# A change to a kernel

A Trainium2 kernel in raw Bass. Each change is traced through the code before it is run; then its result is given, and at the end why.

## The inputs

From the reference program:

~~~python
kernel_name = 'mk_metaformer_d1_conv_nchw384_r4_bbacc4'
~~~

The reference program's inputs, by name, type and shape:

~~~text
x: float32 [4, 96, 56, 56]
L0_conv_xl: float32 [1]
L0_conv_qkv_w: float32 [288, 96]
L0_conv_proj_w: float32 [96, 96]
L0_conv_proj_b: float32 [96]
L0_ffn_gate_w: float32 [96, 4]
L0_ffn_gate_b: float32 [4]
L0_ffn_w1: float32 [4, 96, 384]
L0_ffn_b1: float32 [4, 384]
L0_ffn_w2: float32 [4, 384, 96]
L0_ffn_b2: float32 [4, 96]
~~~

## The kernel

This version passes the check below. Parts that the changes do not touch are left out, as marked.

~~~python
from contextlib import ExitStack
import numpy as np
import concourse.bass as bass
from concourse import mybir
F32 = mybir.dt.float32
F16 = mybir.dt.float16
I32 = mybir.dt.int32
ALU = mybir.AluOpType
ACT = mybir.ActivationFunctionType
AX = mybir.AxisListType
B, C, H, W = 4, 96, 56, 56
SP = 8
G = H // SP
GP = G + 2
N = G * G
K9 = 3 * GP
CELL = SP * SP
PT = 2 * CELL
T = (N + 1) // 2
TR = G
PAIRS = (G + 1) // 2
TU = 4
UT = TU * PT
UNITS = (T + TU - 1) // TU
IMG = H * W
TOK = B * IMG
HEADS = 8
HD = C // HEADS
HALF = 64
ZONE = 32
GROUPS = HEADS * ZONE // 128
E = 4
HID = 4 * C
CH = HID // 128
CB = C + 1
# ... lines 36 to 38 left out
AW = GP * GP + GP
CE = C + E
XC = CE + 2
# ... lines 42 to 46 left out
NORMAL = {0: 2, 4: 3, 9: 4, 10: 5, 12: 6}
SLOTS = (UNITS - 1) * E + 1
ALL = B * SLOTS
def tokens_of(t):
    return min(PT, IMG - t * PT)
def tiles(u):
    return range(u * TU, min(T, u * TU + TU))
def unit_tokens(u):
    return min(UT, IMG - u * UT)
def row_tiles(k):
    return range(k * TR, min(T, k * TR + TR))
def pieces(t):
    rows = [n // G for n in (2 * t, 2 * t + 1)]
# ... lines 60 to 66 left out
def whole(i):
    return i < 3 or (i % SLOTS == SLOTS - 1 and i < ALL - SLOTS) or (i % SLOTS == 0)
def halved(i):
    return sum(not whole(k) for k in range(i + 1))
def constants():
    p = np.arange(128)
    centre = np.zeros((128, C))
    centre[0:C] = np.eye(C) - 1.0 / C
    onehot = (p[:, None] // CELL == np.arange(2)[None]).astype(np.float64)
    zone = (p[:, None] // ZONE == np.arange(4)[None]).astype(np.float64)
    order = np.tile(np.arange(E)[None], (128, 1))
    table = np.concatenate([np.eye(128), centre, onehot, zone, order], axis=1)
    inner = np.zeros((GP, GP))
    inner[1:-1, 1:-1] = 1.0
    row = np.concatenate([inner.reshape(-1), np.zeros(AW - GP * GP)])[None]
    cells = ((np.arange(IMG) // CELL) % G)[None, :] == np.arange(G)[:, None]
# ... lines 83 to 92 stand in the diff
        def sem(name):
            return ctx.enter_context(nc.semaphore(name))
        tab = sb("tab", [128, table.shape[1]])
        at = [0]
# ... lines 97 to 101 left out
        onehot, zone_of, order = cut(2), cut(4), cut(E)
        ident16 = sb("ident16", [128, 128], F16)
        ones16 = sb("ones16", [128, 128], F16)
        scrap = sb("scrap", [1, 8])
        wqkv_sb = sb("wqkv_sb", [C, 2 * HEADS * ZONE + C])
        wproj_sb = sb("wproj_sb", [CB, CE])
# ... lines 108 to 110 left out
        gate_bb = sb("gate_bb", [128, E])
# ... lines 112 to 124 left out
        rc = sb("rc", [PT, B, T])
        cellw = sb("cellw", [PT, T, 2])
        affr = sb("affr", [PT, PAIRS * (TR * NP + 2 * GP)])
# ... lines 128 to 135 left out
        seedp = sb("seedp", [PT, T])
        sg = sb("sg", [C, NP])
        sfw = sb("sfw", [XR, G, NLOG])
        aff = sb("aff", [PT, PAIRS * TR, K9])
# ... lines 140 to 147 stand in the diff
        qm = sb("qm", [128, GROUPS, 4, HALF])
        kk = sb("kk", [128, GROUPS, N])
        vT = sb("vT", [N, HEADS, HD + 1])
# ... lines 151 to 153 left out
        probT = sb("probT", [N, 4, 128])
        arec = sb("arec", [N, HEADS])
        ao = sb("ao", [N, C])
# ... lines 157 to 164 stand in the diff
        gd = sb("gd", [PT, T, E, 4])
        ga = sb("ga", [PT, T, E])
        ge = sb("ge", [PT, T, E])
        h32 = sb("h32", [128, 3, CH, UT])
        hh = sb("hh", [128, 3, CH, UT], F16)
        hl = sb("hl", [128, 2, CH, UT], F16)
        def super_weight(t):
            return affr[:, t * NP:(t + 1) * NP]
        def scale_affinities(engine, k0, k1):
            wide = affr[:].rearrange("p (k q) -> p k q", k=PAIRS)[:, :, 0:TR * NP].rearrange("p k (j n) -> p k j n", j=TR)
# ... lines 175 to 177 left out
            for p0, p1, last, j0, j1, at in ((0, PT, k1, 0, 3, 0), (0, PT, lower, 4, TR, GP), (0, CELL, k1, 3, 4, 0),
                                             (CELL, PT, lower, 3, 4, GP)):
                ins = engine.tensor_tensor(wide[p0:p1, k0:last, j0:j1, at:at + K9], narrow[p0:p1, k0:last, j0:j1, :],
                                           scale[p0:p1, k0:last, j0:j1].unsqueeze(3).to_broadcast(
                                               [p1 - p0, last - k0, j1 - j0, K9]), ALU.mult)
            return ins
        stage = h32[:].rearrange("p i c n -> p (i c n)")
        w1_st = stage[0:CB, 0:E * HID]
        w2_st = stage[:, E * HID:E * HID + E * CH * C]
        ps = ctx.enter_context(nc.psum_tensor("ps", [128, 8, BANK], F32))
        names = """
# ... lines 189 to 195 stand in the diff
            side_done side_act side_dve z_done hh_ready h_ready hl_ready y_done sum_done
            norm1_step norm2_step deviation_step attn_step gate_step last_unit_step""".split()
# ... lines 198 to 232 stand in the diff
            return 20 if b + 2 < B else 19
        def side_at(b, slot, half):
            entry = (TABLE if b + 2 < B else SHORT).get((slot, half))
            if entry is None or b + entry[0] >= B:
# ... lines 237 to 239 left out
        def read_at(b, slot, half):
            entry = side_at(b, slot, half)
# ... lines 242 to 244 left out
        for b in range(B):
            for slot in range(SLOTS):
                for half in range(2):
                    if read_at(b, slot, half):
                        visits.append((read_at(b, slot, half), SIDE))
        number = {v: n for n, (v, _) in enumerate(visits)}
# ... lines 251 to 255 left out
        def reads_up_to(v):
            return sum(reader_of(u) == reader_of(v) for u, _ in visits[0:number[v] + 1])
# ... lines 258 to 263 left out
        def rows_of(b, u):
            return xt[0:min(PT, unit_tokens(u)), b, tiles(u)[0]:tiles(u)[-1] + 1, :]
# ... lines 266 to 312 left out
        def _(sp):
            def load_tokens(b):
                for part, t0, t1 in (("a", 0, T // 2), ("b", T // 2, T)):
                    sp.dma_start(xt[:, b, t0:t1, :], xtok[:, b, t0:t1, :]).then_inc(S[f"x{part}_in{b}"], 16)
            def load_channels(b):
                sp.dma_start(xch[0:C, 0:IMG], x[:, b * IMG:(b + 1) * IMG]).then_inc(S["xch_in"], 16)
# ... lines 319 to 321 left out
            sp.wait_ge(S["pool_set"], 2)
            sp.dma_start(aoT[C:CB, :], inner).then_inc(S["near_in"], 16)
            load_tokens(2)
            sp.wait_ge(S["side_done"], number[(0, "LOG", 3)] + 1)
            load_channels(1)
# ... lines 327 to 346 stand in the diff
                pool.wait_ge(S["affr_ready"], 2 * b + 2)
                pool.wait_ge(S["aff_hi"], 2 * b)
                pool.wait_ge(S["aff_lo"], b)
                pool.tensor_tensor(affn[:], aff[:, 0:T, :], affs[:, 1, 0:T].unsqueeze(2).to_broadcast([PT, T, K9]),
                                   ALU.mult).then_inc(S["aff_ready"], 2)
            def affinities_low(b):
                pool.wait_ge(S["aff_hi"], 2 * b + 1)
                pool.tensor_tensor(aff16[:, :, ZONE:ZONE + K9], affn[:], aff16[:, :, 0:K9], ALU.subtract
                                   ).then_inc(S["aff_lo"], 1)
            def tokens_low(b, r):
# ... lines 357 to 363 stand in the diff
                pool.wait_ge(S["stats_done"], b)
                rstd = rstd1[:, b, :]
                variance(ps1, st1, momp, 1e-6)
# ... lines 367 to 369 left out
                ps1.mark(pool.tensor_tensor(xt[:, b, :, CE], momp[:, 3, :], rstd, ALU.mult))
                ps1.mark(pool.tensor_tensor(momp[:, 0, :], st1[:, :, 1], st1[:, :, 4], ALU.add))
                ps1.link(pool.tensor_scalar(rc[:, b, :], rstd, float(C) ** -0.5 / (SP * SP), None, ALU.mult))
                ps1.link(pool.tensor_scalar(xt[:, b, :, CE + 1], momp[:, 0, :], -1.0, None, ALU.mult))
                pool.wait_ge(S["tab_in"], 16)
                pool.wait_ge(S["side_done"], number[(b - 1, "SF", 3)] + 1)
                pool.tensor_tensor(cellw[:], rstd.unsqueeze(2).to_broadcast([PT, T, 2]),
                                   onehot.unsqueeze(1).to_broadcast([PT, T, 2]), ALU.mult
                                   ).then_inc(S["cell_ready"], 1)
            def pixel_deviation(b):
                pool.wait_ge(S["pixels_done"], b)
                pool.wait_ge(S["xs_ready"], b * G)
# ... lines 382 to 393 left out
            for b in range(B):
                for slot in range(SLOTS):
                    if slot in NORMAL:
                        tokens_low(b, NORMAL[slot])
                    if b + 1 < B:
# ... lines 399 to 404 left out
                        if slot in (unit_slot(b), unit_slot(b) + 1):
                            tokens_low(b + 1, slot - unit_slot(b))
                    if b + 2 < B and slot == 8:
                        deviation(b + 2)
        @block.scalar
        def _(act):
            for dst, src, name in (
# ... lines 412 to 419 stand in the diff
            act.wait_ge(S["xch_in"], 16)
            for dst, src in ((w1_st[0:C, :], w1), (w1_st[C:CB, :], b1), (w2_st, w2), (b2_st[:], b2)):
                act.dma_start(dst, src).then_inc(S["weights_in"], 16)
            def opened(v):
                act.wait_ge(S["side_done"], number[v] + 1)
                return place(v)
            def split_weights():
                act.wait_ge(S["weights_in"], 64)
                act.activation(w1_hi[:], w1_st, ACT.Copy, scale=WS).then_inc(S["w_hi"], 1)
                act.activation(w2_hi[:].rearrange("p a c -> p (a c)"), w2_st, ACT.Copy, scale=WS
                               ).then_inc(S["w_hi"], 1)
                act.activation(b2_hl[0:1, :], b2_st[:], ACT.Copy, scale=WS).then_inc(S["w_hi"], 1)
            def scale_weights():
                act.activation(w2_f[:].rearrange("p a c -> p (a c)"), w2_st, ACT.Copy, scale=WS
                               ).then_inc(S["w_hi"], 1)
            def cells_summed(b, k):
                bank = opened((b, "SF", k))
                rows = slice(1 + 2 * k, 1 + min(G, 2 * k + 2))
                act.copy(sg[:].rearrange("p (i j) -> p i j", j=GP)[:, rows, 1:G + 1],
                         bank[0:C, 0:G * (rows.stop - rows.start)].rearrange("p (i j) -> p i j", j=G)
                         ).then_inc(S["side_act"], 1)
            def cells_centred(b):
                bank = opened((b, "CEN", 0))
                for i in range(3):
                    ins = act.copy(sfw[0:C, :, i * GP:(i + 1) * GP],
                                   bank[0:C, i * GP:(i + G) * GP].rearrange("p (r j) -> p r j", j=GP))
                ins.then_inc(S["side_act"], 1)
            def affinity_exponentials(b, k):
                t0, t1 = half_tiles(k)
                act.wait_ge(S["shifted"], 2 * b + k + 1)
                act.activation(aff[:, t0:t1, :], aff[:, t0:t1, :], ACT.Exp).then_inc(S["exp_ready"], 1)
            def affinity_tanh():
                t0, t1 = half_tiles(1)
                act.wait_ge(S["shifted"], 4)
                act.activation(aff[:, t0:t1, :], aff[:, t0:t1, :], ACT.Tanh, scale=0.5).then_inc(S["aff_tanh"], 1)
                act.wait_ge(S["aff_tanh"], 1)
                act.activation(affd[:], aff[:, t0:t1, :], ACT.Copy, bias=1.0, scale=-1.0).then_inc(S["aff_tanh"], 1)
# ... lines 457 to 473 stand in the diff
                    :, 1:G + 1, 1:G + 1]).then_inc(S["side_act"], 1)
            def attention_tanh(b):
                act.wait_ge(S["side_dve"], reads_up_to((b, "SCO", 0)))
# ... lines 477 to 479 left out
            def first_attention():
                act.wait_ge(S["side_dve"], reads_up_to((0, "SCO", 0)))
                act.activation(prob[:], prob[:], ACT.Exp, scale=float(HD) ** -0.5).then_inc(S["prob_ready"], 1)
            def probabilities_turned(b):
                bank = opened((b, "PRT", 0))
                act.copy(probT[:].rearrange("n h m -> n (h m)"), bank[0:N, :]).then_inc(S["side_act"], 1)
            def heads_turned(b):
                bank = opened((b, "HET", 0))
                act.copy(aoT[0:C, 0:GP * GP].rearrange("p (i j) -> p i j", j=GP)[:, 1:G + 1, 1:G + 1],
                         bank[0:C, 0:N].rearrange("p (i j) -> p i j", j=G)).then_inc(S["side_act"], 1)
            def projected(b, k):
                rows = project_rows(k)
                bank = opened((b, "PRO", k))
                units = slice(rows[0], rows[-1] + 1)
                act.copy(so[0:ZONE, units, :], bank[0:ZONE, 0:len(rows) * CE].rearrange("p (n c) -> p n c", c=CE)
                         ).then_inc(S["so_hi"], 1)
                act.wait_ge(S["so_hi"], 2 * b + k + 1)
                act.copy(so[ZONE:2 * ZONE, units, :], so[0:ZONE, units, :]).then_inc(S["so_mid"], 1)
            def tokens_high(b, r):
# ... lines 499 to 514 stand in the diff
                    act.wait_ge(S["gate_ready"], b)
                act.activation(ge[:], gl[:, b % 2, :, :], ACT.Exp).then_inc(S["gate_exp"], 1)
            def side_read(v):
                b, kind, k = v
                if kind == "SF":
# ... lines 520 to 527 stand in the diff
                    probabilities_turned(b)
                elif kind == "HET":
# ... lines 530 to 537 stand in the diff
                if i < 3:
                    act.wait_ge(S["weights_set"], 3)
                    act.wait_ge(S["w_hi"], 4)
                elif whole(i - 3):
# ... lines 542 to 545 left out
            def hidden_high(i):
# ... lines 547 to 551 left out
                act.copy(hh[:, i % 3, :, 0:width(i)], h32[:, i % 3, :, 0:width(i)]).then_inc(S["hh_ready"], 1)
            for k in range(4):
                cells_summed(0, k)
            cells_centred(0)
            affinity_exponentials(0, 0)
            split_weights()
# ... lines 558 to 570 stand in the diff
            projected(0, 1)
            for k in range(1, 4):
                cells_summed(1, k)
# ... lines 574 to 580 stand in the diff
            hidden_high(0)
            tokens_high(0, 1)
            hidden_full(1)
            hidden_high(1)
            for i in range(ALL):
                b, slot = divmod(i, SLOTS)
# ... lines 587 to 591 left out
                after = divmod(i + 1, SLOTS) + (0,)
                if i + 1 < ALL and read_at(*after):
                    side_read(read_at(*after))
                if slot in NORMAL:
                    tokens_high(b, NORMAL[slot])
                if b + 1 < B:
                    if i == 0:
                        affinity_tanh()
                    if slot == 5:
                        affinities_high(b + 1)
                    if slot == 6:
# ... lines 603 to 609 stand in the diff
                        gate_exponentials(b + 1)
        @block.vector
        def _(dve):
# ... lines 613 to 615 left out
            def opened(v):
                dve.wait_ge(S["side_done"], number[v] + 1)
                return place(v)
            def per_token(v, n):
                return v.unsqueeze(2).to_broadcast([PT, v.shape[1], n])
            def statistics(b, t0, t1):
# ... lines 622 to 647 left out
            def logits(b, k):
                t0, t1 = logit_tiles(b, k)
# ... lines 650 to 655 left out
                dve.tensor_copy(xt[:, b, t0:t1, C:CE], z[:, :, K9:NLOG]).then_inc(S["side_dve"], 1)
            def affinity_shift(k):
                t0, t1 = half_tiles(k)
                n1.settle()
                n1.link(dve.tensor_reduce(affs[:, 0, t0:t1], aff[:, t0:t1, :], AX.X, ALU.max))
                dve.tensor_tensor(aff[:, t0:t1, :], aff[:, t0:t1, :], per_token(affs[:, 0, t0:t1], K9), ALU.subtract
                                  ).then_inc(S["shifted"], 1)
            def affinity_quotient():
                t0, t1 = half_tiles(1)
# ... lines 665 to 668 left out
            def affinity_sums(b, k):
                t0, t1 = half_tiles(k)
# ... lines 671 to 680 left out
            def affinities_scaled(b):
                dve.wait_ge(S["scale_ready"], 2 * b + 2)
                dve.wait_ge(S["side_done"], number[(b - 1, "SFT", 0)] + 1)
                scale_affinities(dve, 0, PAIRS).then_inc(S["affr_ready"], 2)
            def first_weights(k):
                t0, t1 = half_tiles(k)
# ... lines 687 to 723 left out
            def projected(b, k):
                rows = project_rows(k)
# ... lines 726 to 728 left out
                dve.tensor_tensor(so[2 * ZONE:3 * ZONE, units, :],
                                  bank[0:ZONE, 0:len(rows) * CE].rearrange("p (n c) -> p n c", c=CE),
                                  so[0:ZONE, units, :], ALU.subtract).then_inc(S["side_dve"], 1)
            def add_pixels(b, r):
                bank = opened((b, "PIX", r))
                rows = rows_of(b, r)[:, :, 0:CE]
# ... lines 735 to 737 left out
            def pixel_statistics(b, r):
                dve.wait_ge(S["side_dve"], reads_up_to((b, "PIX", r)))
# ... lines 740 to 756 left out
            def normalise(b, r):
                dve.wait_ge(S["norm_ready"], b + 1)
                if b > 0:
                    dve.wait_ge(S["xhi_ready"], (b - 1) * G + r + 1)
                    dve.wait_ge(S["xlo_ready"], (b - 1) * G + r + 1)
# ... lines 762 to 767 left out
            def gate_logits(b):
                g = gl[:, b % 2, :, :]
                dve.wait_ge(S["norm_ready"], b + 1)
                if b >= 2:
                    dve.wait_ge(S["sum_done"], (b - 1) * SLOTS)
# ... lines 773 to 775 left out
                dve.tensor_tensor(g, g, over_experts(gs[:, 0, :]), ALU.subtract).then_inc(S["gate_shifted"], 1)
# ... lines 777 to 802 left out
            def split_weights(which):
                if which[0] == 0:
                    dve.wait_ge(S["weights_in"], 64)
                    dve.wait_ge(S["w_hi"], 3)
                split = ((w1_hi[:], w1_lo[:], w1_st), (b2_hl[0:1, :], b2_low[:], b2_st[:]),
                         (w2_hi[:].rearrange("p a c -> p (a c)"), w2_lo[:].rearrange("p a c -> p (a c)"), w2_st))
                for n in which:
                    hi, lo, src = split[n]
                    dve.scalar_tensor_tensor(out=lo, in0=src, scalar=WS, in1=hi, op0=ALU.mult, op1=ALU.subtract
                                             ).then_inc(S["weights_set"], 1)
            def side_read(v):
                b, kind, k = v
# ... lines 815 to 838 left out
            def add_expert(i):
# ... lines 840 to 844 left out
                if i > 0:
                    dve.wait_ge(S["sum_done"], i)
# ... lines 847 to 856 left out
                ins.then_inc(S["sum_done"], 1)
            for n, what in enumerate((scrap[:], sg[:], b2_hl[:], affr[:], xch[:, IMG:])):
                dve.memset(what, 0.0).then_inc(S["zeros_set"], 1)
            dve.wait_ge(S["zeros_set"], 5)
# ... lines 861 to 865 left out
            dve.tensor_copy(ident16[:], ident).then_inc(S["ident16_set"], 1)
            dve.wait_ge(S["gatew_done"], 1)
            dve.tensor_copy(gate_c[:], ps[0:C, 0, 0:E]).then_inc(S["gatew_set"], 1)
            dve.wait_ge(S["gatew_set"], 1)
            dve.tensor_copy(sfw[0:C, :, K9:NLOG], gate_c[:].unsqueeze(1).to_broadcast([C, G, E])
                            ).then_inc(S["gatew_set"], 1)
            dve.wait_ge(S["gatew_done"], 2)
            dve.wait_ge(S["small_in"], 64)
            dve.tensor_copy(wproj_sb[:, C:CE], ps[0:CB, 1, 0:E]).then_inc(S["gatew_set"], 1)
# ... lines 875 to 889 left out
            dve.wait_ge(S["pool_set"], 4)
# ... lines 891 to 911 left out
            for i in range(ALL):
                b, slot = divmod(i, SLOTS)
                first, second = read_at(b, slot, 0), read_at(b, slot, 1)
# ... lines 915 to 922 left out
                if b + 1 < B:
# ... lines 924 to 931 left out
                    for v in (first, second):
                        if v and v[1] == "PIX":
                            pixel_statistics(b + 1, v[2])
                    if slot == unit_slot(b):
                        normalise(b + 1, 0)
                        gate_logits(b + 1)
                    if slot == unit_slot(b) + 1:
# ... lines 939 to 941 left out
                    if slot == 24:
                        gate_sums(b + 1)
                        gate_weights(b + 1)
# ... lines 945 to 952 stand in the diff
            def bank(v):
                u = before_in_bank(v)
                if u is not None:
                    pe.wait_ge(S[reader_of(u)], reads_up_to(u))
                return place(v)
            def share(n, part, parts):
                return range(n * part // parts, n * (part + 1) // parts)
            def sum_cells(b, k, part, parts):
                v = (b, "SF", k)
# ... lines 962 to 965 left out
                for j in share(len(row_tiles(k)), part, parts):
# ... lines 967 to 970 left out
                if part == parts - 1:
                    ins.then_inc(S["side_done"], 1)
            def centre_cells(b):
                pe.wait_ge(S["side_act"], reads_up_to((b, "SF", 3)))
                o = bank((b, "CEN", 0))
                pe.matmul(o[0:C, 0:NP], centring, sg[:], start=True, stop=True).then_inc(S["side_done"], 1)
            def logits(b, k, part, parts):
                t0, t1 = logit_tiles(b, k)
                v = (b, "LOG", k)
                if part == 0:
                    if k == 0:
                        pe.wait_ge(S["side_act"], reads_up_to((b, "CEN", 0)))
                        pe.wait_ge(S["xch_in"], 16 * (b + 1))
                    bank(v)
                for t in [t0 + j for j in share(t1 - t0, part, parts)]:
                    for p0, p1, r in pieces(t):
                        ins = pe.matmul(place(v)[p0:p1, (t - t0) * NLOG:(t - t0 + 1) * NLOG], xch[:, t * PT + p0:t * PT + p1],
                                        sfw[:, r, :], start=True, stop=True)
                if part == parts - 1:
                    ins.then_inc(S["side_done"], 1)
            def sum_super(b, part, parts):
                v = (b, "SFT", 0)
                if part == 0:
                    bank(v)
                for t in share(T, part, parts):
                    if t in HALF_T:
                        pe.wait_ge(S["affr_ready"], 2 * b + HALF_T.index(t) + 1)
                    n = tokens_of(t)
                    ins = pe.matmul(place(v)[0:NP, 0:XC], super_weight(t)[0:n, :], xt[0:n, b, t, :], start=(t == 0),
# ... lines 1000 to 1014 stand in the diff
                pe.transpose(o[0:C, 0:NP], sftT[:], ident[0:NP, 0:NP]).then_inc(S["side_done"], 1)
            def queries(b):
                pe.wait_ge(S["side_act"], reads_up_to((b, "SUPT", 0)))
                o = bank((b, "QKV", 0))
                for n in range(2 * GROUPS):
                    pe.matmul(o[:, n * N:(n + 1) * N], wqkv_sb[:, n * 128:(n + 1) * 128], sfn[:], start=True,
                              stop=True)
                pe.matmul(o[0:N, 2 * GROUPS * N:2 * GROUPS * N + C], sfn[:], wqkv_sb[:, 2 * HEADS * ZONE:],
                          start=True, stop=True).then_inc(S["side_done"], 1)
            def scores(b):
                pe.wait_ge(S["side_dve"], reads_up_to((b, "QKV", 0)))
                o = bank((b, "SCO", 0))
# ... lines 1027 to 1030 left out
                ins.then_inc(S["side_done"], 1)
            def turn_probabilities(b):
# ... lines 1033 to 1036 left out
                ins.then_inc(S["side_done"], 1)
            def heads(b):
                pe.wait_ge(S["side_act"], reads_up_to((b, "PRT", 0)))
                o = bank((b, "HEA", 0))
                for h in range(HEADS):
                    g, r = divmod(h, 4)
                    ins = pe.matmul(o[0:N, h * (HD + 1):(h + 1) * (HD + 1)], probT[:, r, g * HALF:g * HALF + N],
                                    vT[:, h, :], start=True, stop=True)
                ins.then_inc(S["side_done"], 1)
            def turn_heads(b):
                pe.wait_ge(S["side_dve"], reads_up_to((b, "HEA", 0)))
                o = bank((b, "HET", 0))
                pe.transpose(o[0:C, 0:N], ao[:], ident[0:N, 0:N]).then_inc(S["side_done"], 1)
            def project(b, k):
                if k == 0:
                    pe.wait_ge(S["side_act"], reads_up_to((b, "HET", 0)))
                o = bank((b, "PRO", k))
                for n, r in enumerate(project_rows(k)):
                    ins = pe.matmul(o[0:ZONE, n * CE:(n + 1) * CE], aoT[:, r * GP:r * GP + ZONE], wproj_sb[:],
# ... lines 1056 to 1062 stand in the diff
                o = bank((b, "PIX", r))
# ... lines 1064 to 1081 stand in the diff
                if kind == "SF":
                    sum_cells(b, k, part, parts)
                elif kind == "CEN":
                    centre_cells(b)
                elif kind == "LOG":
# ... lines 1087 to 1094 stand in the diff
                    queries(b)
                elif kind == "SCO":
                    scores(b)
                elif kind == "PRT":
                    turn_probabilities(b)
                elif kind == "HEA":
                    heads(b)
                elif kind == "HET":
                    turn_heads(b)
                elif kind == "PRO":
# ... lines 1105 to 1126 stand in the diff
                y = ps[:, sum_bank(i), 0:TU * C].rearrange("p (t c) -> p t c", c=C)
                if all_experts(i):
                    parts = [(j * CELL, j) for j in range(E)]
                    bias = b2_hl[:].rearrange("p (t c) -> p t c", c=C)
                else:
                    parts = [(j * PT, e) for j in range(TU)]
                    bias = b2_hl[:, e * C:(e + 1) * C].unsqueeze(1).to_broadcast([128, TU, C])
                if sum_bank(i) == SIDE:
                    pe.wait_ge(S[reader_of(visits[-1][0])], reads_up_to(visits[-1][0]))
                elif i > 0:
                    pe.wait_ge(S["sum_done"], i if sum_bank(i - 1) == Y else i - 1)
                pe.matmul(y, ones16[:], bias, start=True, stop=False, skip_group_check=True)
# ... lines 1139 to 1162 left out
            pe.wait_ge(S["pool_set"], 1)
# ... lines 1164 to 1166 left out
            pe.matmul(ps[0:C, 0, 0:E], centring, gate_st[:], start=True, stop=True).then_inc(S["gatew_done"], 1)
            pe.wait_ge(S["zeros_set"], 5)
            for v, _, part, parts in BEFORE:
                if v == (0, "LOG", 0):
                    pe.wait_ge(S["gatew_set"], 1)
                    pe.matmul(ps[0:CB, 1, 0:E], projx_sb[:], gate_c[:], start=True, stop=True
                              ).then_inc(S["gatew_done"], 1)
                    pe.wait_ge(S["gatew_set"], 2)
                    pe.wait_ge(S["cells_in"], 32)
                    pe.wait_ge(S["ident16_set"], 1)
                if v == (0, "QKV", 0):
                    pe.wait_ge(S["near_in"], 16)
                    pe.wait_ge(S["small_in"], 64)
                    pe.wait_ge(S["gatew_set"], 3)
                    pe.wait_ge(S["pool_set"], 4)
                side(v, part, parts)
                if v[1] in ("SUPT", "PRT", "HEA", "HET"):
                    keep_busy(3)
# ... lines 1185 to 1191 stand in the diff
            for where in (3, 4, 5):
                pe.wait_ge(S[reader_of(last_before_slots(where))], reads_up_to(last_before_slots(where)))
            first_layer(1)
            for v, _, part, parts in BETWEEN:
                side(v, part, parts)
            pe.wait_ge(S[reader_of(last_before_slots(Y))], reads_up_to(last_before_slots(Y)))
            for i in range(ALL):
                b, slot = divmod(i, SLOTS)
# ... lines 1200 to 1206 left out
def kernel(x, L0_conv_xl, L0_conv_qkv_w, L0_conv_proj_w, L0_conv_proj_b, L0_ffn_gate_w, L0_ffn_gate_b, L0_ffn_w1,
           L0_ffn_b1, L0_ffn_w2, L0_ffn_b2):
    import concourse.bacc as bacc
# ... lines 1210 to 1216 stand in the diff
    wqkv = np.concatenate([wqk.reshape(C, -1), wqkv[:, 2].reshape(C, C)], axis=1)
    by_cell = np.asarray(x).reshape(B, C, G, SP, G, SP).transpose(1, 0, 2, 4, 3, 5).reshape(C, B, IMG)
    xtok = np.zeros((B, T * PT, XC), np.float32)
    xtok[:, 0:IMG, 0:C] = by_cell.transpose(1, 2, 0)
    arrays = {
        "x": lay(by_cell.reshape(C, TOK)),
        "xtok": lay(xtok.reshape(B, T, PT, XC).transpose(2, 0, 1, 3)),
        "table": table,
# ... lines 1225 to 1231 stand in the diff
        "projx": lay(np.concatenate([np.asarray(L0_conv_proj_w), np.asarray(L0_conv_proj_b)[:, None]], axis=1)),
        "gate_w": lay(L0_ffn_gate_w),
        "gate_b": lay(L0_ffn_gate_b).reshape(1, E),
        "w1": lay(np.asarray(L0_ffn_w1).transpose(1, 0, 2).reshape(C, E * HID)),
        "b1": lay(L0_ffn_b1).reshape(1, E * HID),
        "w2": lay(np.asarray(L0_ffn_w2).reshape(E, CH, 128, C).transpose(2, 0, 1, 3).reshape(128, E * CH * C)),
        "b2": lay(L0_ffn_b2).reshape(1, E * C),
    }
    nc = bacc.Bacc("TRN2", target_bir_lowering=False, num_devices=1)
    args = [nc.dram_tensor(n, a.shape, mybir.dt.from_np(a.dtype), kind="ExternalInput").ap()
            for n, a in arrays.items()]
    out = nc.dram_tensor("out", [TOK, C], F32, kind="ExternalOutput").ap()
    build(nc, *args, out)
    r = run_bass_kernel_spmd(nc, [arrays], core_ids=[0])
    return r.results[0]["out"].reshape(B, G, G, SP, SP, C).transpose(0, 5, 1, 3, 2, 4).reshape(B, C, H, W)
~~~

## The check

Each version is built for the chip and then run in the instruction-level simulator with its race detector on. The run must end, and the outputs must be finite and agree with the reference within bounds. A version can fail by a data race, a semaphore race, a deadlock, NaN or inf, wrong values, a read of memory that it has not written, or a refusal by the build. The simulator fills memory that was never written with NaN and refuses most reads of bytes that still belong to an earlier tile.

## Change 1, to the kernel above

~~~diff
--- before.py
+++ after.py
@@ -83,10 +83,8 @@
     col = np.tile(np.arange(GP), 3)
     near = np.where(np.abs(col[None] - (np.arange(G) + 1)[:, None]) <= 1, 0.0, NEG)
     near = np.tile(np.concatenate([near, np.zeros((G, E))], axis=1), (1, G))
-    ones = np.tile(np.concatenate([np.ones(IMG), np.zeros(IMG)]), 2)[None]
-    return (table.astype(np.float32), row.astype(np.float32), cells.astype(np.float32), near.astype(np.float32),
-            ones.astype(np.float16))
-def build(nc, x, xtok, table, inner, cells, near, ones, wqkv, wproj, bproj, projx, gate_w, gate_b, w1, b1, w2, b2, out):
+    return (table.astype(np.float32), row.astype(np.float32), cells.astype(np.float32), near.astype(np.float32))
+def build(nc, x, xtok, table, inner, cells, near, wqkv, wproj, bproj, projx, gate_w, gate_b, w1, b1, w2, b2, out):
     with ExitStack() as ctx:
         def sb(name, shape, dt=F32):
             return ctx.enter_context(nc.sbuf_tensor(name, shape, dt))
@@ -140,8 +138,8 @@
         affn = sb("affn", [PT, T, K9])
         affd = sb("affd", [PT, T - HALF_T[1], K9])
         affs = sb("affs", [PT, 3, PAIRS * TR])
-        aff16 = sb("aff16", [PT, T, 3 * ZONE], F16)
-        affT = sb("affT", [3 * ZONE, IMG], F16)
+        aff16 = sb("aff16", [PT, T, 128], F16)
+        affT = sb("affT", [128, T, PT], F16)
         srec = sb("srec", [NP, 2])
         sftT = sb("sftT", [NP, C])
         sfn = sb("sfn", [C, N])
@@ -157,8 +155,8 @@
         aoT = sb("aoT", [CB, AW])
         so = sb("so", [3 * ZONE, G, CE], F16)
         xs = sb("xs", [PT, T, C])
-        x16 = sb("x16", [PT, T, 2, C], F16)
-        xhl = sb("xhl", [CB, 2, 2, IMG], F16)
+        x16 = sb("x16", [PT, T, 2, 128], F16)
+        xhl = sb("xhl", [128, 2, T, 2, PT], F16)
         gl = sb("gl", [PT, 2, T, E])
         gs = sb("gs", [PT, 3, T])
         gw = sb("gw", [PT, T, 3 * 7])
@@ -189,7 +187,7 @@
             tab_in small_in gatew_in weights_in near_in cells_in xa_in0 xa_in1 xa_in2 xa_in3
             xb_in0 xb_in1 xb_in2 xb_in3
             xch_in b2_moved out_stored
-            ones_in zeros_set pool_set ident16_set gatew_done gatew_set w_hi weights_set
+            turned aff_turned zeros_set pool_set ident16_set gatew_done gatew_set w_hi weights_set
             cell_ready stats_done pixels_done shifted exp_ready scale_ready aff_ready affr_ready aff_tanh
             aff_hi aff_lo prob_tanh prob_ready so_hi so_mid norm_ready xs_ready xhi_ready xlo_ready
             gate_shifted gate_exp gate_ready
@@ -198,35 +196,30 @@
         S = {n: sem(n) for n in names}
         Y, SIDE = 6, 7
         IDLE = 2
-        READER = {"SF": "act", "CEN": "act", "LOG": "dve", "SFT": "dve", "AFT": "act", "SUPT": "act", "QKV": "dve",
-                  "SCO": "dve", "PRT": "act", "HEA": "dve", "HET": "act", "PRO": "dve", "PIX": "dve", "TRN": "act"}
+        READER = {"SF": "act", "CEN": "act", "LOG": "dve", "SFT": "dve", "SUPT": "act", "QKV": "dve",
+                  "SCO": "dve", "PRT": "act", "HEA": "dve", "HET": "act", "PRO": "dve", "PIX": "dve"}
         ROTATE = (SIDE, Y, 5, 4, 3)
         first = ([(0, "SF", k) for k in range(4)] + [(0, "CEN", 0)] + [(0, "LOG", k) for k in range(4)]
-                 + [(0, "SFT", 0), (0, "AFT", 0), (0, "SUPT", 0), (0, "AFT", 1), (0, "QKV", 0), (0, "AFT", 2),
-                    (0, "SCO", 0), (0, "AFT", 3), (0, "PRT", 0), (0, "HEA", 0), (0, "HET", 0), (0, "PRO", 0),
-                    (0, "PRO", 1)] + [(0, "PIX", u) for u in range(UNITS)])
+                 + [(0, "SFT", 0), (0, "SUPT", 0), (0, "QKV", 0), (0, "SCO", 0), (0, "PRT", 0), (0, "HEA", 0),
+                    (0, "HET", 0), (0, "PRO", 0), (0, "PRO", 1)] + [(0, "PIX", u) for u in range(UNITS)])
         then = {(0, "QKV", 0): [((1, "SF", 0), 0, 0, 2)], (0, "SCO", 0): [((1, "SF", 0), 0, 1, 2)],
                 (0, "PRO", 1): [((1, "SF", 1), 1, 0, 2)], (0, "PIX", 3): [((1, "SF", 1), 1, 1, 2)],
                 (0, "PIX", 4): [((1, "SF", 2), 0, 0, 1)],
                 (0, "PIX", 6): [((1, "SF", 3), 1, 0, 1), ((1, "CEN", 0), 0, 0, 1), ((1, "LOG", 0), Y, 0, 1),
-                                ((0, "TRN", 0), 3, 0, 1), ((1, "LOG", 1), SIDE, 0, 2)]}
+                                ((1, "LOG", 1), SIDE, 0, 2)]}
         BEFORE = []
         for n, v in enumerate(first):
             BEFORE += [(v, ROTATE[n % 5], 0, 1)] + then.get(v, [])
         BETWEEN = [((1, "LOG", 1), SIDE, 1, 2)]
-        EARLY = {(1, 1): (0, "TRN", 1), (3, 0): (0, "TRN", 2),
-                 (3, 1): (1, "SFT", 0, 0, 4), (4, 0): (1, "SFT", 0, 1, 4), (4, 1): (1, "SFT", 0, 2, 4),
+        EARLY = {(3, 1): (1, "SFT", 0, 0, 4), (4, 0): (1, "SFT", 0, 1, 4), (4, 1): (1, "SFT", 0, 2, 4),
                  (5, 0): (1, "SFT", 0, 3, 4), (5, 1): (1, "SUPT", 0), (6, 0): (1, "QKV", 0), (6, 1): (1, "SCO", 0),
-                 (7, 0): (0, "TRN", 3), (8, 0): (1, "PRT", 0), (8, 1): (1, "HEA", 0), (9, 0): (1, "HET", 0),
-                 (9, 1): (1, "PRO", 0), (10, 0): (1, "PRO", 1), (10, 1): (1, "AFT", 0), (11, 1): (1, "PIX", 0),
-                 (12, 0): (1, "AFT", 1), (12, 1): (1, "PIX", 1), (13, 0): (0, "TRN", 4), (13, 1): (1, "PIX", 2),
-                 (20, 1): (0, "TRN", 6), (22, 1): (1, "TRN", 0)}
-        TABLE = {**EARLY, (14, 0): (1, "AFT", 2), (14, 1): (1, "PIX", 3), (15, 0): (2, "SF", 0), (15, 1): (1, "PIX", 4),
-                 (16, 0): (1, "AFT", 3), (16, 1): (1, "PIX", 5), (17, 0): (0, "TRN", 5), (17, 1): (1, "PIX", 6),
-                 (18, 0): (2, "SF", 1), (18, 1): (2, "SF", 2), (19, 0): (2, "SF", 3), (19, 1): (2, "CEN", 0),
-                 (20, 0): (2, "LOG", 0), (21, 0): (2, "LOG", 1), (21, 1): (2, "LOG", 2), (22, 0): (2, "LOG", 3)}
-        SHORT = {**EARLY, (14, 0): (1, "AFT", 2), (14, 1): (1, "PIX", 3), (15, 0): (1, "AFT", 3), (15, 1): (1, "PIX", 4),
-                 (16, 0): (1, "PIX", 5), (16, 1): (1, "PIX", 6), (17, 0): (0, "TRN", 5)}
+                 (8, 0): (1, "PRT", 0), (8, 1): (1, "HEA", 0), (9, 0): (1, "HET", 0),
+                 (9, 1): (1, "PRO", 0), (10, 0): (1, "PRO", 1), (11, 1): (1, "PIX", 0), (12, 1): (1, "PIX", 1),
+                 (13, 1): (1, "PIX", 2), (14, 1): (1, "PIX", 3), (15, 1): (1, "PIX", 4), (16, 1): (1, "PIX", 5)}
+        TABLE = {**EARLY, (12, 0): (2, "SF", 0), (13, 0): (2, "SF", 1), (14, 0): (2, "SF", 2), (15, 0): (2, "SF", 3),
+                 (16, 0): (2, "CEN", 0), (17, 0): (2, "LOG", 0), (17, 1): (1, "PIX", 6), (18, 0): (2, "LOG", 1),
+                 (19, 0): (2, "LOG", 2), (20, 0): (2, "LOG", 3)}
+        SHORT = {**EARLY, (16, 0): (1, "PIX", 6)}
         def pixels_over(b):
             return 17 if b + 2 < B else 16
         def unit_slot(b):
@@ -327,20 +320,51 @@
             load_tokens(3)
             sp.wait_ge(S["weights_set"], 2)
             sp.dma_start(b2_hl[1:2, :], b2_low[:]).then_inc(S["b2_moved"], 16)
+            def turn_tokens(b, u):
+                sp.wait_ge(S["xhi_ready"], b * G + u + 1)
+                sp.wait_ge(S["xlo_ready"], b * G + u + 1)
+                if u == 0 and b >= 2:
+                    sp.wait_ge(S["z_done"], (b - 1) * SLOTS)
+                sp.wait_ge(S["turned"], (b * UNITS + u) * 16)
+                n = min(PT, unit_tokens(u))
+                t0, t1 = tiles(u)[0], tiles(u)[-1] + 1
+                sp.dma_start(xhl[:, b % 2, t0:t1, :, 0:n], x16[0:n, t0:t1, :, :], transpose=True).then_inc(S["turned"], 16)
+            def turn_affinities(b):
+                sp.wait_ge(S["aff_hi"], 2 * b + 2)
+                sp.wait_ge(S["aff_lo"], b + 1)
+                if b > 0:
+                    sp.wait_ge(S["side_done"], number[(b - 1, "PIX", UNITS - 1)] + 1)
+                sp.dma_start(affT[:].rearrange("p t n -> p (t n)"), aff16[:].rearrange("p t n -> p (t n)"),
+                             transpose=True).then_inc(S["aff_turned"], 16)
+            def store(b, u):
+                first, n = b * IMG + u * UT, unit_tokens(u)
+                sp.wait_ge(S["sum_done"], b * SLOTS + min(SLOTS, (u + 1) * E))
+                sp.dma_start(out[first:first + n, :].rearrange("(t p) c -> p t c", p=min(n, PT)),
+                             rows_of(b, u)[:, :, 0:C]).then_inc(S["out_stored"], 16)
+            turn_affinities(0)
+            sp.wait_ge(S["pool_set"], 8)
+            turn_tokens(0, 0)
+            turn_tokens(0, 1)
             for b in range(B):
                 if b + 2 < B:
                     sp.wait_ge(S["side_done"], number[last_logits(b + 1)] + 1)
                     load_channels(b + 2)
-                for u in range(UNITS):
-                    first, n = b * IMG + u * UT, unit_tokens(u)
-                    sp.wait_ge(S["sum_done"], b * SLOTS + min(SLOTS, (u + 1) * E))
-                    sp.dma_start(out[first:first + n, :].rearrange("(t p) c -> p t c", p=min(n, PT)),
-                                 rows_of(b, u)[:, :, 0:C]).then_inc(S["out_stored"], 16)
+                for slot in range(SLOTS):
+                    if slot - 1 in NORMAL:
+                        turn_tokens(b, NORMAL[slot - 1])
+                    if b + 1 < B and slot == 7:
+                        turn_affinities(b + 1)
+                    if slot % E == 0 and slot > 0:
+                        store(b, slot // E - 1)
+                    if b + 1 < B and slot - 1 in (unit_slot(b), unit_slot(b) + 1):
+                        turn_tokens(b + 1, slot - 1 - unit_slot(b))
+                store(b, UNITS - 1)
             sp.wait_ge(S["out_stored"], B * UNITS * 16)
         @block.gpsimd
         def _(pool):
             for n, (what, value) in enumerate((
-                    (ones16[:], 1.0), (aoT[:], 0.0), (vT[:], 1.0), (qm[:], 0.0), (gw[:], 0.0), (aff16[:], 0.0))):
+                    (ones16[:], 1.0), (aoT[:], 0.0), (vT[:], 1.0), (qm[:], 0.0), (gw[:], 0.0), (aff16[:], 0.0),
+                    (x16[:, :, :, C:128], 0.0), (x16[:, :, 0, C:CB], 1.0))):
                 pool.memset(what, value).then_inc(S["pool_set"], 1)
                 pool.wait_ge(S["pool_set"], n + 1)
             def affinity_weights(b):
@@ -357,7 +381,7 @@
                 pool.wait_ge(S["xs_ready"], b * G + r + 1)
                 pool.wait_ge(S["xhi_ready"], b * G + r + 1)
                 rows = slice(tiles(r)[0], tiles(r)[-1] + 1)
-                pool.tensor_tensor(x16[:, rows, 1, :], xs[:, rows, :], x16[:, rows, 0, :], ALU.subtract
+                pool.tensor_tensor(x16[:, rows, 1, 0:C], xs[:, rows, :], x16[:, rows, 0, 0:C], ALU.subtract
                                    ).then_inc(S["xlo_ready"], 1)
             ps1 = Steps(pool, "deviation_step")
             def deviation(b):
@@ -412,8 +436,7 @@
                     (tab[:], table, "tab_in"), (gate_st[:], gate_w, "gatew_in"), (projx_sb[:], projx, "gatew_in"),
                     (sfw[C:XR, :, :].rearrange("p r n -> p (r n)"), near, "cells_in"), (xch[C:XR, 0:IMG], cells, "cells_in"),
                     (wproj_sb[0:C, 0:C], wproj, "small_in"), (wproj_sb[C:CB, 0:C], bproj, "small_in"),
-                    (wqkv_sb[:], wqkv, "small_in"), (gate_bb[:], gate_b.to_broadcast([128, E]), "small_in"),
-                    (xhl[C:CB, :, :, :].rearrange("p i h n -> p (i h n)"), ones, "ones_in")):
+                    (wqkv_sb[:], wqkv, "small_in"), (gate_bb[:], gate_b.to_broadcast([128, E]), "small_in")):
                 act.dma_start(dst, src).then_inc(S[name], 16)
             act.wait_ge(S["zeros_set"], 2)
             act.activation(scrap[:, 2:3], scrap[:, 0:1], ACT.Exp)
@@ -457,17 +480,11 @@
             def affinities_high(b):
                 act.wait_ge(S["aff_ready"], 2 * b + 2)
                 if b > 0:
-                    act.wait_ge(S["side_done"], number[(b - 1, "AFT", 3)] + 1)
+                    act.wait_ge(S["aff_turned"], b * 16)
                 else:
                     act.wait_ge(S["pool_set"], 6)
                 for zone in (0, 2):
                     act.copy(aff16[:, :, zone * ZONE:zone * ZONE + K9], affn[:]).then_inc(S["aff_hi"], 1)
-            def affinities_turned(b, k):
-                bank = opened((b, "AFT", k))
-                first = row_tiles(k)[0] * PT
-                n = min(IMG - first, TR * PT)
-                act.copy(affT[:, first:first + n], bank[0:3 * ZONE, 0:n // 2].bitcast(F16)
-                         ).then_inc(S["side_act"], 1)
             def super_turned(b):
                 bank = opened((b, "SUPT", 0))
                 act.copy(sfn[:].rearrange("p (i j) -> p i j", j=G), bank[0:C, 0:NP].rearrange("p (i j) -> p i j", j=GP)[
@@ -499,16 +516,9 @@
                 act.wait_ge(S["xs_ready"], b * G + r + 1)
                 if b > 0:
                     act.wait_ge(S["xlo_ready"], (b - 1) * G + r + 1)
-                    act.wait_ge(S["side_done"], number[(b - 1, "TRN", r)] + 1)
+                    act.wait_ge(S["turned"], ((b - 1) * UNITS + r + 1) * 16)
                 rows = slice(tiles(r)[0], tiles(r)[-1] + 1)
-                act.copy(x16[:, rows, 0, :], xs[:, rows, :]).then_inc(S["xhi_ready"], 1)
-            def tokens_turned(b, r):
-                bank = opened((b, "TRN", r))
-                if r == 0 and b >= 2:
-                    act.wait_ge(S["z_done"], (b - 1) * SLOTS)
-                n = unit_tokens(r)
-                act.copy(xhl[0:C, b % 2, :, r * UT:r * UT + n],
-                         bank[0:C, 0:n].bitcast(F16).rearrange("p (h n) -> p h n", h=2)).then_inc(S["side_act"], 1)
+                act.copy(x16[:, rows, 0, 0:C], xs[:, rows, :]).then_inc(S["xhi_ready"], 1)
             def gate_exponentials(b):
                 act.wait_ge(S["gate_shifted"], b + 1)
                 if b > 0:
@@ -520,8 +530,6 @@
                     cells_summed(b, k)
                 elif kind == "CEN":
                     cells_centred(b)
-                elif kind == "AFT":
-                    affinities_turned(b, k)
                 elif kind == "SUPT":
                     super_turned(b)
                 elif kind == "PRT":
@@ -530,8 +538,6 @@
                     heads_turned(b)
                 elif kind == "PRO":
                     projected(b, k)
-                elif kind == "TRN":
-                    tokens_turned(b, k)
             def hidden_full(i):
                 z = ps[:, CH * (i % 2):CH * (i % 2) + CH, 0:width(i)]
                 act.wait_ge(S["z_done"], i + 1)
@@ -558,13 +564,9 @@
             affinity_exponentials(0, 1)
             affinities_high(0)
             scale_weights()
-            affinities_turned(0, 0)
             super_turned(0)
-            affinities_turned(0, 1)
-            affinities_turned(0, 2)
             first_attention()
             cells_summed(1, 0)
-            affinities_turned(0, 3)
             probabilities_turned(0)
             heads_turned(0)
             projected(0, 0)
@@ -574,7 +576,6 @@
             cells_centred(1)
             tokens_high(0, 0)
             gate_exponentials(0)
-            tokens_turned(0, 0)
             affinity_exponentials(1, 0)
             act.activation(scrap[:, 5:6], scrap[:, 0:1], ACT.Gelu)
             hidden_full(0)
@@ -603,7 +604,7 @@
                         attention_tanh(b + 1)
                     if slot in (unit_slot(b), unit_slot(b) + 1):
                         tokens_high(b + 1, slot - unit_slot(b))
-                    if slot == 23:
+                    if slot == 22:
                         if b + 2 < B:
                             affinity_exponentials(b + 2, 0)
                             affinity_exponentials(b + 2, 1)
@@ -945,8 +946,8 @@
                 if b + 2 < B:
                     if slot in (3, 4, 5, 6, 8):
                         statistics(b + 2, *{3: (0, 8), 4: (8, 12), 5: (12, 17), 6: (17, 20), 8: (20, T)}[slot])
-                    if slot in (21, 22):
-                        affinity_shift(slot - 21)
+                    if slot in (19, 21):
+                        affinity_shift((slot - 19) // 2)
                 add_expert(i)
         @block.tensor
         def _(pe):
@@ -1000,15 +1001,6 @@
                                     stop=(t == T - 1), skip_group_check=True)
                 if part == parts - 1:
                     ins.then_inc(S["side_done"], 1)
-            def turn_affinities(b, k):
-                pe.wait_ge(S["aff_hi"], 2 * b + 2)
-                pe.wait_ge(S["aff_lo"], b + 1)
-                o = bank((b, "AFT", k))
-                for j, t in enumerate(row_tiles(k)):
-                    n = tokens_of(t)
-                    ins = pe.transpose(o[0:3 * ZONE, j * CELL:j * CELL + n // 2].bitcast(F16), aff16[0:n, t, :],
-                                       ident16[0:n, 0:n])
-                ins.then_inc(S["side_done"], 1)
             def turn_super_back(b):
                 pe.wait_ge(S["side_dve"], reads_up_to((b, "SFT", 0)))
                 o = bank((b, "SUPT", 0))
@@ -1056,7 +1048,7 @@
                                     start=True, stop=True)
                 ins.then_inc(S["side_done"], 1)
             def pixels(b, r):
-                pe.wait_ge(S["side_act"], reads_up_to((b, "AFT", tiles(r)[-1] // TR)))
+                pe.wait_ge(S["aff_turned"], (b + 1) * 16)
                 k = int(pieces(tiles(r)[-1])[-1][2] in project_rows(1))
                 pe.wait_ge(S["so_mid"], 2 * b + k + 1)
                 pe.wait_ge(S["side_dve"], reads_up_to((b, "PRO", k)))
@@ -1064,18 +1056,8 @@
                 for j, t in enumerate(tiles(r)):
                     for p0, p1, grid_row in pieces(t):
                         p1 = min(p1, tokens_of(t))
-                        ins = pe.matmul(o[p0:p1, j * CE:(j + 1) * CE], affT[:, t * PT + p0:t * PT + p1],
+                        ins = pe.matmul(o[p0:p1, j * CE:(j + 1) * CE], affT[0:3 * ZONE, t, p0:p1],
                                         so[:, grid_row, :], start=True, stop=True)
-                ins.then_inc(S["side_done"], 1)
-            def turn_tokens(b, r):
-                pe.wait_ge(S["xhi_ready"], b * G + r + 1)
-                pe.wait_ge(S["xlo_ready"], b * G + r + 1)
-                o = bank((b, "TRN", r))
-                for half in range(2):
-                    for j, t in enumerate(tiles(r)):
-                        n = tokens_of(t)
-                        c0 = (half * unit_tokens(r) + j * PT) // 2
-                        ins = pe.transpose(o[0:C, c0:c0 + n // 2].bitcast(F16), x16[0:n, t, half, :], ident16[0:n, 0:n])
                 ins.then_inc(S["side_done"], 1)
             def side(v, part=0, parts=1):
                 b, kind, k = v
@@ -1087,8 +1069,6 @@
                     logits(b, k, part, parts)
                 elif kind == "SFT":
                     sum_super(b, part, parts)
-                elif kind == "AFT":
-                    turn_affinities(b, k)
                 elif kind == "SUPT":
                     turn_super_back(b)
                 elif kind == "QKV":
@@ -1105,22 +1085,21 @@
                     project(b, k)
                 elif kind == "PIX":
                     pixels(b, k)
-                elif kind == "TRN":
-                    turn_tokens(b, k)
             def first_layer(i):
                 b, slot = divmod(i, SLOTS)
                 r, e = divmod(slot, E)
                 if e == 0:
-                    pe.wait_ge(S["side_act"], reads_up_to((b, "TRN", r)))
+                    pe.wait_ge(S["turned"], (b * UNITS + r + 1) * 16)
                 if i >= 2:
                     pe.wait_ge(S["h_ready"], i - 1)
                 m = unit_tokens(r)
+                t0, t1 = tiles(r)[0], tiles(r)[-1] + 1
                 for c in range(CH):
                     for k in range(width(i) // m):
                         w0 = (e + k) * HID + c * 128
                         for n, (ww, half) in enumerate(((w1_hi, 0), (w1_hi, 1), (w1_lo, 0))):
                             ins = pe.matmul(ps[:, CH * (i % 2) + c, k * m:(k + 1) * m], ww[:, w0:w0 + 128],
-                                            xhl[:, b % 2, half, r * UT:r * UT + m], start=(n == 0), stop=(n == 2))
+                                            xhl[0:CB, b % 2, t0:t1, half, 0:min(m, PT)], start=(n == 0), stop=(n == 2))
                 ins.then_inc(S["z_done"], 1)
             def second_layer(i):
                 e = i % SLOTS % E
@@ -1185,7 +1164,6 @@
             pe.wait_ge(S["weights_set"], 3)
             pe.wait_ge(S["w_hi"], 4)
             pe.wait_ge(S["b2_moved"], 16)
-            pe.wait_ge(S["ones_in"], 16)
             for where in (0, 1):
                 pe.wait_ge(S[reader_of(last_before_slots(where))], reads_up_to(last_before_slots(where)))
             first_layer(0)
@@ -1210,7 +1188,7 @@
     from concourse.bass_utils import run_bass_kernel_spmd
     def lay(a):
         return np.ascontiguousarray(np.asarray(a))
-    table, inner, cells, near, ones = constants()
+    table, inner, cells, near = constants()
     wqkv = np.asarray(L0_conv_qkv_w).reshape(HEADS, 3, HD, C).transpose(3, 1, 0, 2)
     wqk = np.zeros((C, 2, HEADS, ZONE), np.float32)
     wqk[:, :, :, 0:HD] = wqkv[:, 0:2]
@@ -1225,7 +1203,6 @@
         "inner": inner,
         "cells": cells,
         "near": near,
-        "ones": ones,
         "wqkv": lay(wqkv),
         "wproj": lay(np.asarray(L0_conv_proj_w).T),
         "bproj": lay(L0_conv_proj_b).reshape(1, C),
~~~

### Trace

1. The hunks in order.
- `constants`/`build`: `ones` removed.
- Buffers: `aff16` becomes [128, 25, 128], `affT` [128, 25, 128], `x16` [128, 25, 2, 128], `xhl` [128, 2, 25, 2, 128], all fp16.
- Semaphores: `ones_in` out; `turned`, `aff_turned` in.
- Schedule: AFT and TRN leave `READER`, `first`, `then`, `EARLY`, `TABLE`, `SHORT`. SF, CEN and LOG of batch b+2 move earlier; PIX entries are repacked.
- SP: DMA transposes `turn_tokens` and `turn_affinities`, plus `store` by slot.
- Pool: two more memsets, `tokens_low` narrowed to 0:C.
- ACT: `ones` load and AFT/TRN reads removed; waits change to `turned` and `aff_turned`; exponentials move from slot 23 to 22.
- DVE: `affinity_shift` at slots 19 and 21.
- PE: two transposes removed; `pixels` and `first_layer` wait on DMA and use the new layouts.
- Host: `ones` dropped.

2. Values of the padding. The old row 96 of `xhl` held ones for half 0 and zeros for half 1. Now `(x16[:, :, :, C:128], 0.0)` then `(x16[:, :, 0, C:CB], 1.0)` run with a `pool_set` wait between them, and SP waits `pool_set` 8 before its first token transpose. ACT and Pool afterwards write only 0:C. Column 96 is therefore 1 for half 0 and 0 for half 1, and `xhl[0:CB, ...]` reads rows 0 to 96. The bias row is equivalent.

3. Transpose legality. Elements are fp16, the destination is SBUF, and the issuer is SP. The Trainium skill's DMA page asks for HWDGE, a 2-byte type, partitions in multiples of 16 and 32-byte alignment. Here n is 128, or 64 for unit 6, and row offsets are multiples of 256 bytes. For units 0 to 5 `turn_tokens` maps [n, 4, 2, 128] to [128, 4, 2, n]. `turn_affinities` uses two [128, 3200] views instead. Is that the same block transpose? In 128-column blocks it gives `affT[p, t, n] = aff16[n, t, p]`, which `pixels` expects. How the builder interprets the flat form is not printed, so this remains a risk rather than a finding.

4. Crossbar streams. All transposes come from SP, so there is one stream; the DMA page's corruption hazard concerns two different streams. The only possible overlap is an affinity transpose beside a token transpose on that stream, over disjoint buffers.

5. `turned` counts. Before transpose number b*7+u, SP waits `turned >= (b*UNITS+u)*16`, so increments never mix between two in-flight token DMAs. Calls for batch 0 are 0, 1 early, then units 2, 3, 4, 5, 6 at SP slots 1, 5, 10, 11, 13; units 0, 1 of batch 1 come at 21, 22. That is strict order. PE waits 16 for unit 0 and `(b*7+r+1)*16` in general, up to 448. The Trainium skill says only the full 16 means landed, and these are full multiples with predecessors complete.

6. Reuse of `x16`. ACT's `tokens_high(b, r)` waits `((b-1)*UNITS+r+1)*16`, the completed read of that unit. Pool's low half follows `xhi_ready` from that ACT copy, so it is ordered too. Transposes wait for both `xhi_ready` and `xlo_ready`. Closed.

7. Reuse of `xhl`. For b = 2, u = 0, SP waits `z_done >= 25`: all 25 first layers of batch 0 finished with parity 0. Later units follow on SP. For b = 3 it waits 50. Closed.

8. Affinities. SP waits `aff_hi` 2b+2, `aff_lo` b+1, and for b > 0 the last PIX of the preceding batch. For batches 0, 1 and 2 PIX 6 is last: `first` orders batch 0, while `TABLE` places PIX 5 at (16,1) and PIX 6 at (17,1). ACT refills `aff16` after `aff_turned >= b*16`; Pool's middle zone follows `aff_hi`. PE waits `(b+1)*16`, with one affinity DMA outstanding. Both write-after-read paths close.

9. Could SP deadlock? At start SP waits `weights_set` 2, then turns affinities 0; PE's PIX depends on that DMA. The DVE calls to `split_weights` are in lines left out, so their position cannot be checked. Token unit 0 allows `first_layer(0)`, which allows `hidden_full(0)` then `tokens_high(0, 1)`, then unit 1. In batch 0, store 0 waits `sum_done` 4; unit 1 was already turned. Unit 3 at slot 5 follows it and serves i = 12. Unit 6 at slot 13 follows store 2 with `sum_done` 12 and serves i = 24. Store 4, at slot 20, needs only 20 before batch 1's unit 0 at slot 21, used at i = 25. No printed cycle appears.

10. Earlier SF and LOG. SF of batch 2 starts at slot 12, after Pool's `deviation(b + 2)` at slot 8. CEN is at 16, LOG at 17, 18, 19, 20. Shifts at 19 and 21 follow LOG 0/1 and LOG 2/3; exponentials at 22 wait `shifted`. `load_channels(2)` is issued at the beginning of batch 0's SP loop, `load_channels(3)` at batch 1's, before LOG's `xch_in` waits. Closed.

11. `SHORT` for b = 2. `EARLY` keeps `(16, 1): (1, "PIX", 5)` and `SHORT` adds `(16, 0): (1, "PIX", 6)`. Batch 3 therefore visits PIX 6 before PIX 5. `number` follows `visits`, so bank and reader counts adapt. Does Pool see all statistics? DVE runs `pixel_statistics` for `first`, then `second`: 6, then 5. Pool waits `pixels_done` b. Which statistic increments it lies in left-out lines 740 to 756. An increment tied to unit 6 would release Pool before unit 5; an increment after both units would not. This cannot be settled from the text. `affT` is not refilled after batch 3, so step 8 holds.

12. First PSUM phase. With `ROTATE`, PIX 6 of batch 0 lands at n = 24, bank 3. `first_layer(1)` writes banks 3 to 5 only after waits over `(3, 4, 5)`. Banks 0 and 1 used by batch 1's SF and CEN are awaited before `first_layer(0)`. ACT's order SUPT, SF(1,0), PRT, HET matches the visits. Closed.

13. Matmul reads. The normal moving operand is [97, 4, 128], 512 columns, and unit 6 gives [97, 1, 64]. Only transposed columns are read. `affT[0:96, t, p0:p1]` stays within the three zones. Neither reads unwritten bytes. Removing `ones_in` removes its only printed wait along with its load.

14. SBUF growth is 1600 + 128 + 3200 + 512 = 5440 bytes per partition; the total cannot be formed.

15. Weighing. The riskiest new access is PE's read of `xhl`, closed by `pe.wait_ge(S["turned"], (b * UNITS + r + 1) * 16)` and the serialized producer. Two items remain open: the reversed PIX pair, possibly an early `pixels_done`, and the flat affinity transpose. The printed waits establish no failure, so the forecast is a pass with substantial doubt.

Verdict before the run: it passes the check (chance of passing: 50 in 100).

### Result

The version was refused by the build.

~~~text
AssertionError: DMA transpose output [[3200, 128], [1, 3200]] ([step, size] per dimension) must address, in order, exactly what the instruction writes: on each of 128 partitions, 25 run(s) of 128 consecutive elements, one per 128 source columns. Each run starts 0 elements after the one before: the output's middle step rounded toward 0 to a multiple of 16, or 0 with no middle dimension or one of size 1. A contiguous [128, 25, 128] output always matches.
  line 1221, in kernel: build(nc, *args, out)
  line 305, in build: @block.sync
  line 344, in _: turn_affinities(0)
  line 337, in turn_affinities: sp.dma_start(affT[:].rearrange("p t n -> p (t n)"), aff16[:].rearrange("p t n -> p (t n)"),
~~~

## Trying a fix

The message refuses the destination in `turn_affinities(0)`. `affT[:].rearrange("p t n -> p (t n)")` gives the pattern [[3200, 128], [1, 3200]], which has no middle dimension. The 3200 source columns make 25 blocks of 128, and the instruction takes the step between their runs from the middle dimension, here 0. All 25 runs would start together, whereas the pattern names 3200 successive elements. Step 3 left this flat form as a risk. The change's added `affT[:].rearrange` line sets it off. A repair must supply a run step of 128: `affT[:]` is already the contiguous [128, 25, 128]. `turn_tokens`, not yet reached, has two middle dimensions, t and half; whether the builder folds them is not shown, so they are best merged into one explicit step of 128.

~~~diff
--- before.py
+++ after.py
@@ -329,5 +329,7 @@
                 n = min(PT, unit_tokens(u))
                 t0, t1 = tiles(u)[0], tiles(u)[-1] + 1
-                sp.dma_start(xhl[:, b % 2, t0:t1, :, 0:n], x16[0:n, t0:t1, :, :], transpose=True).then_inc(S["turned"], 16)
+                sp.dma_start(xhl[:].rearrange("p i t h n -> p i (t h) n")[:, b % 2, 2 * t0:2 * t1, 0:n],
+                             x16[:].rearrange("p t h c -> p (t h c)")[0:n, t0 * 256:t1 * 256],
+                             transpose=True).then_inc(S["turned"], 16)
             def turn_affinities(b):
                 sp.wait_ge(S["aff_hi"], 2 * b + 2)
@@ -335,5 +337,5 @@
                 if b > 0:
                     sp.wait_ge(S["side_done"], number[(b - 1, "PIX", UNITS - 1)] + 1)
-                sp.dma_start(affT[:].rearrange("p t n -> p (t n)"), aff16[:].rearrange("p t n -> p (t n)"),
+                sp.dma_start(affT[:], aff16[:].rearrange("p t n -> p (t n)"),
                              transpose=True).then_inc(S["aff_turned"], 16)
             def store(b, u):
~~~

The affinity destination becomes the contiguous form that the message accepts. Token units 0 to 5 get 8 runs of 128 from 1024 columns, and unit 6 gets 2 runs of 64 at step 128, a multiple of 16. Bytes, waits and counts stay unchanged. Remaining risks are a shape check on the later matmul from `xhl`, the reversed PIX pair of step 11, and an ordering fault that the refused build hid. Passing is more likely than not. Chance of passing: 62 in 100.

The patched version failed with a data race.

~~~text
RaceCondition: Single-core race (core 0)
READ(st2) without proper synchronization with prior op WRITE(st2) which is DVE instruction #875, but this READ is only synchronized with DVE instructions through #874.
Prior Instruction I-3069 : DVE BNStats wait:S[side_dve]>=66 out=[dt.float32@st2_set+120:[[150, 128], [1, 6]]] in=[dt.float32@xt_set+9690:[[10200, 128], [1, 96]]] 
Current Instruction I-596 :  PL TensorTensor wait:S[gate_shifted]>=3 out=[dt.float32@momp_set+100:[[125, 128], [1, 25]]] in=[dt.float32@st2_set+1:[[150, 128], [6, 25]], dt.float32@st2_set+4:[[150, 128], [6, 25]]] op=AluOpType.add  update:S[deviation_step]++1
~~~

### A second try, on top of the first

The first fault is gone: the build accepted both transposes, and a second fault that it hid now shows, the one step 11 left open. DVE #875 writes `st2` at offset 120, tile 20 at six values a tile, from `xt` at 9690 = 95 * 102: batch 3, tile 20, the first of unit 5. Pool's read covers all 25 tiles but is ordered only through #874. The added `SHORT` puts PIX 6 at (16, 0), while `EARLY` keeps PIX 5 at (16, 1), so `pixel_statistics` takes unit 6 first. Likely unit 6 raises `pixels_done`, in a left-out line; the release then precedes unit 5. A repair must make unit 6 last. `TABLE` already runs 5 before 6, so exchanging the two in `SHORT` suffices.

~~~diff
--- before.py
+++ after.py
@@ -220,5 +220,5 @@
                  (16, 0): (2, "CEN", 0), (17, 0): (2, "LOG", 0), (17, 1): (1, "PIX", 6), (18, 0): (2, "LOG", 1),
                  (19, 0): (2, "LOG", 2), (20, 0): (2, "LOG", 3)}
-        SHORT = {**EARLY, (16, 0): (1, "PIX", 6)}
+        SHORT = {**EARLY, (16, 0): (1, "PIX", 5), (16, 1): (1, "PIX", 6)}
         def pixels_over(b):
             return 17 if b + 2 < B else 16
~~~

Unit 5 now precedes unit 6 in batch 3, as in the other batches, so the last statistics come before the release that Pool awaits. Both visits stay in slot 16, `pixels_over` still holds, and `number` and the reader counts follow the new order. No buffer or semaphore count changes. What remains is a later fault in batch 3, such as another race or wrong values, since the run stopped at this race. A pass is likely. Chance of passing: 83 in 100.

The patched version passed the check.

The run confirms both repairs in the simulator; the patched version was not run on a chip. The patch cures both faults and keeps the DMA transposes; it adds no wait and gives up nothing of the change but the order of two visits. That unit 6 raises `pixels_done` is inferred, since its line is left out; the race and the pass fit it. The word "must" in the two tries is too strong: one transpose per tile, or an increment of `pixels_done` after the statistics of both units, would answer the same faults, though neither was run.

## Why change 1 failed

Two rules decide. By the build's message, the output of a DMA transpose must name exactly the runs that the instruction writes, so with more than 128 source columns the block dimension has to survive in it. Before the change PE transposed one tile at a time, and no such pattern arose.

A count releases a reader only for the work ordered before its increment. The old `SHORT` ran PIX 5 at (16, 0) and PIX 6 at (16, 1), which kept all the statistics before Pool's read.

On a chip. The build refuses this version, so no program exists and nothing reaches a chip.

The trace in hindsight. Step 3 reached the right lines, asked whether the "two [128, 3200] views" gave the same block transpose, and left that "a risk rather than a finding". The shapes gave grounds for more. A plain transpose of a 128 by 3200 source has 3200 rows, yet the output has 128 partitions, so the block structure must come from somewhere, and flattening erased the dimension that carried it. The neighbouring `turn_tokens` keeps its tile and half dimensions, and that contrast was printed.

Step 11 is correct that `SHORT` puts PIX 6 before PIX 5 for batch 3, and it named the outcome that the second run showed: Pool released before unit 5's statistics. The increment lies in a left-out line, but the removed `SHORT` and the new `TABLE` both run 5 before 6, so the reversed pair broke an order that every other batch keeps. Step 15 weighed both doubts and still forecast a pass.

To carry over. When a DMA transpose takes more than 128 source columns, check that the output keeps a middle dimension with one run per 128 source columns, at a step that is a multiple of 16 elements. Flattening it away leaves the runs a step of 0, by the message's rule. When a schedule is repacked, check that the increment which releases a reader still comes after all the work that the reader needs.
